# A change to a kernel

A Trainium2 kernel in Tile for eight cores. Each change is traced through the code before it is run; then its result is given, and at the end why.

## The inputs

From the reference program:

~~~python
kernel_name = 'mk_conv_seq_d2_conv_nchw512_3912d8'
~~~

The reference program's inputs, by name, type and shape, before any split over the cores:

~~~text
x: bfloat16 [8, 512, 32, 32]
L0_conv_Wq: bfloat16 [512, 512]
L0_conv_bq: bfloat16 [512]
L0_conv_Wk: bfloat16 [512, 512]
L0_conv_bk: bfloat16 [512]
L0_conv_Wv: bfloat16 [512, 512]
L0_conv_bv: bfloat16 [512]
L0_conv_Wo: bfloat16 [512, 512]
L0_conv_bo: bfloat16 [512]
L0_conv_Wsp: bfloat16 [8, 512]
L0_conv_bsp: bfloat16 [8]
L0_conv_Wse1: bfloat16 [32, 512]
L0_conv_bse1: bfloat16 [32]
L0_conv_Wse2: bfloat16 [512, 32]
L0_conv_bse2: bfloat16 [512]
L0_conv_gamma: bfloat16 [512]
L0_conv_beta: bfloat16 [512]
L1_conv_PE: bfloat16 [32, 32, 32]
L1_conv_Wq: bfloat16 [256, 512]
L1_conv_bq: bfloat16 [256]
L1_conv_Wk: bfloat16 [256, 512]
L1_conv_bk: bfloat16 [256]
L1_conv_Wv: bfloat16 [512, 512]
L1_conv_bv: bfloat16 [512]
L1_conv_W1: bfloat16 [512, 512]
L1_conv_b1: bfloat16 [512]
L1_conv_W2: bfloat16 [512, 512]
L1_conv_b2: bfloat16 [512]
~~~

## The kernel

This version passes the check below.

~~~python
import math
import numpy as np
from concourse import mybir
BF = mybir.dt.bfloat16
F32 = mybir.dt.float32
AF = mybir.ActivationFunctionType
OP = mybir.AluOpType
AX = mybir.AxisListType
NT = 8
CT = 4
H = 8
def input_shard_spec():
    return {"x": (("core_a", "core_b", "hbm"), None, None, None)}
def _pool_tables():
    n = np.arange(1024)
    r, c = n // 32, n % 32
    pm = np.zeros((1024, 49), np.float32)
    up = np.zeros((49, 1024), np.float32)
    for i in range(7):
        r0, r1 = math.floor(i * 32 / 7), math.ceil((i + 1) * 32 / 7)
        for j in range(7):
            c0, c1 = math.floor(j * 32 / 7), math.ceil((j + 1) * 32 / 7)
            pm[(r >= r0) & (r < r1) & (c >= c0) & (c < c1), i * 7 + j] = 1.0
    cell = (r * 7 // 32) * 7 + (c * 7 // 32)
    up[cell, n] = 1.0
    return pm, up
def kernel(tc, ins, outs):
    nc = tc.nc
    out = outs[0]
    pm_np, up_np = _pool_tables()
    import ml_dtypes
    pm_d = nc.inline_tensor(np.ascontiguousarray(pm_np.reshape(8, 128, 49).transpose(1, 0, 2)), name="pm_tab")
    up_d = nc.inline_tensor(up_np.astype(ml_dtypes.bfloat16), name="up_tab")
    id_d = nc.inline_tensor(np.eye(128).astype(ml_dtypes.bfloat16), name="id_tab")
    rep_d = nc.inline_tensor(np.tile(np.eye(32), (1, 4)).astype(ml_dtypes.bfloat16), name="rep_tab")
    from contextlib import ExitStack
    with ExitStack() as es:
        cp = es.enter_context(tc.sbuf_pool(name="const", bufs=1))
        wp = es.enter_context(tc.sbuf_pool(name="work", bufs=1))
        ep = es.enter_context(tc.sbuf_pool(name="epool", bufs=6))
        sp = es.enter_context(tc.sbuf_pool(name="small", bufs=2))
        ps_s = es.enter_context(tc.psum_pool(name="ps_s", bufs=2))
        ps_av = es.enter_context(tc.psum_pool(name="ps_av", bufs=1))
        ps_pj = es.enter_context(tc.psum_pool(name="ps_pj", bufs=2))
        xs = cp.tile([128, CT, 1024], BF, name="xs", tag="tA")
        xin = ins["x"].rearrange("b (t p) h w -> p (b t) (h w)", p=128)
        for t in range(CT):
            (nc.sync if t % 2 == 0 else nc.scalar).dma_start(out=xs[:, t, :], in_=xin[:, t, :])
        ident = cp.tile([128, 128], BF, name="ident")
        nc.scalar.dma_start(out=ident[:], in_=id_d[:, :])
        vecs = [
            ("L0_conv_bq", 4), ("L0_conv_bk", 4), ("L0_conv_bv", 4), ("L0_conv_bse2", 4),
            ("L0_conv_gamma", 4), ("L0_conv_beta", 4), ("L1_conv_b1", 4), ("L1_conv_b2", 4),
            ("L1_conv_bq", 2), ("L1_conv_bk", 2),
        ]
        nrow = sum(k for _, k in vecs)
        vrow = cp.tile([nrow, 128], BF, name="vrow")
        col = {}
        o = 0
        for name, k in vecs:
            nc.gpsimd.dma_start(out=vrow[o:o + k, :], in_=ins[name].rearrange("(k p) -> k p", p=128))
            col[name] = o
            o += k
        wsp = cp.tile([8, 512], BF, name="wsp")
        nc.gpsimd.dma_start(out=wsp[:], in_=ins["L0_conv_Wsp"][:, :])
        wse2 = cp.tile([128, CT, 32], BF, name="wse2")
        nc.gpsimd.dma_start(out=wse2[:], in_=ins["L0_conv_Wse2"].rearrange("(t p) j -> p t j", p=128))
        wse1 = cp.tile([32, 512], BF, name="wse1")
        nc.gpsimd.dma_start(out=wse1[:], in_=ins["L0_conv_Wse1"][:, :])
        bse1 = cp.tile([32, 1], BF, name="bse1")
        nc.gpsimd.dma_start(out=bse1[:], in_=ins["L0_conv_bse1"].rearrange("(p f) -> p f", f=1))
        rows = cp.tile([1, 512 * 3 + 8], BF, name="rows")
        for i, nm in enumerate(["L0_conv_bv", "L0_conv_bo", "L1_conv_bv"]):
            nc.gpsimd.dma_start(out=rows[:, 512 * i:512 * (i + 1)], in_=ins[nm].rearrange("(o f) -> o f", o=1))
        nc.gpsimd.dma_start(out=rows[:, 1536:1544], in_=ins["L0_conv_bsp"].rearrange("(o f) -> o f", o=1))
        pm = cp.tile([128, NT, 49], F32, name="pm")
        nc.gpsimd.dma_start(out=pm[:], in_=pm_d[:, :, :])
        up = cp.tile([49, 1024], BF, name="up")
        nc.gpsimd.dma_start(out=up[:], in_=up_d[:, :])
        rep = cp.tile([32, 128], BF, name="rep")
        nc.gpsimd.dma_start(out=rep[:], in_=rep_d[:, :])
        pe = cp.tile([32, 1024], BF, name="pe")
        nc.gpsimd.dma_start(out=pe[:], in_=ins["L1_conv_PE"].rearrange("d h w -> d (h w)"))
        wT = {}
        for nm in ["L0_conv_Wq", "L0_conv_Wk", "L0_conv_Wv", "L0_conv_Wo", "L1_conv_Wq", "L1_conv_Wk",
                   "L1_conv_Wv", "L1_conv_W1", "L1_conv_W2"]:
            ro = ins[nm].shape[0]
            w = cp.tile([128, CT, ro], BF, name="wT_" + nm)
            nc.sync.dma_start_transpose(out=w[:, :, :], in_=ins[nm][:, :])
            wT[nm] = w
        ones = cp.tile([1, 512], BF, name="ones")
        nc.vector.memset(ones[:], 1.0)
        vt_ps = ps_pj.tile([128, 512], BF, tag="pj")
        nc.tensor.transpose(vt_ps[:, 0:nrow], vrow[:, :], ident[0:nrow, 0:nrow])
        vcol = cp.tile([128, nrow], F32, name="vcol")
        nc.vector.tensor_copy(vcol[:], vt_ps[:, 0:nrow])
        w_ps = ps_pj.tile([128, 512], BF, tag="pj")
        for t in range(CT):
            nc.tensor.transpose(w_ps[:, t * 8:t * 8 + 8], wsp[:, t * 128:(t + 1) * 128], ident[0:8, 0:8])
            nc.tensor.transpose(w_ps[:, 64 + t * 32:64 + (t + 1) * 32], wse1[:, t * 128:(t + 1) * 128], ident[0:32, 0:32])
        wspT = cp.tile([128, CT, 8], BF, name="wspT")
        nc.vector.tensor_copy(wspT[:], w_ps[:, 0:32].rearrange("p (t k) -> p t k", t=CT))
        wse1T = cp.tile([128, CT, 32], BF, name="wse1T")
        nc.vector.tensor_copy(wse1T[:], w_ps[:, 64:192].rearrange("p (t k) -> p t k", t=CT))
        w2_ps = ps_pj.tile([128, 512], BF, tag="pj")
        for t in range(CT):
            nc.tensor.transpose(w2_ps[0:32, t * 128:(t + 1) * 128], wse2[:, t, :], ident[:, :])
        wse2T = cp.tile([32, 512], BF, name="wse2T")
        nc.vector.tensor_copy(wse2T[:], w2_ps[0:32, :])
        psum_x = cp.tile([128, CT], F32, name="psum_x")
        junk = wp.tile([128, 1024], BF, name="junk")
        for t in range(CT):
            if t % 2 == 0:
                nc.vector.tensor_reduce(psum_x[:, t:t + 1], xs[:, t, :], AX.X, OP.add)
            else:
                nc.scalar.activation(junk[:], xs[:, t, :], AF.Copy, accum_out=psum_x[:, t:t + 1])
        pooled = cp.tile([128, CT], BF, name="pooled")
        nc.vector.tensor_scalar(pooled[:], psum_x[:], 1.0 / 1024, None, OP.mult)
        h1_ps = ps_pj.tile([128, 512], F32, tag="pj")
        for t in range(CT):
            nc.tensor.matmul(h1_ps[0:32, 0:1], wse1T[:, t, :], pooled[:, t:t + 1], start=t == 0, stop=t == CT - 1)
        h1 = cp.tile([32, 1], BF, name="h1")
        nc.vector.tensor_scalar(h1[:], h1_ps[0:32, 0:1], bse1[:], 0.0, OP.add, OP.max)
        cw_ps = ps_pj.tile([128, 512], F32, tag="pj")
        for t in range(CT):
            nc.tensor.matmul(cw_ps[:, t:t + 1], wse2T[:, t * 128:(t + 1) * 128], h1[:], start=True, stop=True)
        cw = cp.tile([128, CT], F32, name="cw")
        b = col["L0_conv_bse2"]
        nc.vector.tensor_tensor(cw[:], cw_ps[:, 0:CT], vcol[:, b:b + CT], OP.add)
        nc.scalar.activation(cw[:], cw[:], AF.Tanh, scale=0.5)
        nc.vector.tensor_scalar(cw[:], cw[:], 0.5, 0.5, OP.mult, OP.add)
        xf = cp.tile([128, CT, 1024], BF, name="xf", tag="txf")
        for t in range(CT):
            nc.vector.tensor_scalar(xf[:, t, :], xs[:, t, :], cw[:, t:t + 1], None, OP.mult)
        xmean = cp.tile([128, CT], BF, name="xmean")
        nc.vector.tensor_tensor(xmean[:], pooled[:], cw[:], OP.mult)
        sp_ps = ps_pj.tile([128, 512], F32, tag="pj")
        for n in range(NT):
            for t in range(CT):
                nc.tensor.matmul(sp_ps[:, n * 8:n * 8 + 8], xs[:, t, n * 128:(n + 1) * 128], wspT[:, t, :],
                                 start=(n == 0 and t == 0), stop=False, skip_group_check=True)
            nc.tensor.matmul(sp_ps[:, n * 8:n * 8 + 8], ones[:, 0:128], rows[:, 1536:1544],
                             start=False, stop=True, skip_group_check=True)
        th = cp.tile([128, 64], F32, name="th")
        nc.scalar.activation(th[:], sp_ps[:, 0:64], AF.Tanh, scale=0.5)
        mg_ps = ps_pj.tile([128, 512], F32, tag="pj")
        for n in range(NT):
            nc.tensor.matmul(mg_ps[0:49, 0:8], pm[:, n, :], th[:, n * 8:n * 8 + 8], start=n == 0, stop=n == NT - 1)
        mgb = cp.tile([49, 8], BF, name="mgb")
        nc.vector.tensor_scalar(mgb[:], mg_ps[0:49, 0:8], 0.0, None, OP.is_gt)
        mt_ps = ps_pj.tile([128, 512], F32, tag="pj")
        for n in range(NT):
            nc.tensor.matmul(mt_ps[:, n * 8:n * 8 + 8], up[:, n * 128:(n + 1) * 128], mgb[:], start=True, stop=True)
        mtok = cp.tile([128, NT, H], F32, name="mtok")
        nc.vector.tensor_copy(mtok[:], mt_ps[:, 0:64].rearrange("p (n h) -> p n h", n=NT))
        minv = cp.tile([128, NT, H], F32, name="minv")
        nc.vector.tensor_scalar(minv[:], mtok[:], -1.0, 1.0, OP.mult, OP.add)
        mrow = cp.tile([8, 1024], BF, name="mrow")
        for c in range(2):
            mr_ps = ps_pj.tile([128, 512], F32, tag="pj")
            nc.tensor.matmul(mr_ps[0:8, :], mgb[:], up[:, c * 512:(c + 1) * 512], start=True, stop=True)
            nc.vector.tensor_scalar(mrow[:, c * 512:(c + 1) * 512], mr_ps[0:8, :], -1.0, 1.0, OP.mult, OP.add)
        qk = {}
        qd = {}
        for nm in "qk":
            qk[nm] = cp.tile([128, CT, 1024], BF, name=f"{nm}0", tag=f"t{nm}")
            qd[nm] = cp.tile([128, CT, 1024], BF, name=f"{nm}0d", tag=f"t{nm}d")
        def proj_qk0(t):
            for nm, w, bn in (("q", "L0_conv_Wq", "L0_conv_bq"), ("k", "L0_conv_Wk", "L0_conv_bk")):
                for c in range(2):
                    p = ps_pj.tile([128, 512], F32, tag="pj")
                    for ct in range(CT):
                        nc.tensor.matmul(p[:], wT[w][:, ct, t * 128:(t + 1) * 128], xf[:, ct, c * 512:(c + 1) * 512],
                                         start=ct == 0, stop=ct == CT - 1)
                    bc = col[bn] + t
                    nc.vector.tensor_scalar(qk[nm][:, t, c * 512:(c + 1) * 512], p[:], vcol[:, bc:bc + 1], None, OP.add)
                for j in range(2):
                    nc.sync.dma_start(out=qd[nm][64 * j:64 * j + 64, t, :], in_=qk[nm][64 - 64 * j:128 - 64 * j, t, :])
        v0 = cp.tile([128, NT, H, 66], BF, name="v0", tag="tv")
        def proj_v0(m):
            p = ps_pj.tile([128, 512], F32, tag="pj")
            for ct in range(CT):
                nc.tensor.matmul(p[:], xf[:, ct, m * 128:(m + 1) * 128], wT["L0_conv_Wv"][:, ct, :], start=ct == 0, stop=False)
            nc.tensor.matmul(p[:], ones[:, 0:128], rows[:, 0:512], start=False, stop=True)
            mb = mtok[:, m, :].unsqueeze(2).to_broadcast([128, H, 64])
            nc.vector.tensor_tensor(v0[:, m, :, 0:64], p[:].rearrange("p (h d) -> p h d", h=H), mb, OP.mult)
            nc.vector.tensor_copy(v0[:, m, :, 64:65], mtok[:, m, :].unsqueeze(2))
        proj_qk0(0)
        for m in range(NT):
            proj_v0(m)
        mv = cp.tile([128, CT, 8], BF, name="mv")
        nc.vector.memset(mv[:], 0.0)
        mv_ps = ps_pj.tile([128, 512], F32, tag="pj")
        for t in range(CT):
            for ct in range(CT):
                nc.tensor.matmul(mv_ps[:, t:t + 1], wT["L0_conv_Wv"][:, ct, t * 128:(t + 1) * 128], xmean[:, ct:ct + 1],
                                 start=ct == 0, stop=ct == CT - 1)
        for t in range(CT):
            for j in range(2):
                b = col["L0_conv_bv"] + t
                nc.vector.tensor_tensor(mv[64 * j:64 * j + 64, t, 2 * t + j:2 * t + j + 1], mv_ps[64 * j:64 * j + 64, t:t + 1],
                                        vcol[64 * j:64 * j + 64, b:b + 1], OP.add)
        u_ps = ps_pj.tile([128, 512], F32, tag="pj")
        for ct in range(CT):
            nc.tensor.matmul(u_ps[0:8, :], mv[:, ct, :], wT["L0_conv_Wo"][:, ct, :], start=ct == 0, stop=ct == CT - 1)
        u = cp.tile([8, 512], BF, name="u")
        nc.vector.tensor_copy(u[:], u_ps[0:8, :])
        at = cp.tile([128, NT, 512], BF, name="at", tag="tA")
        for h in range(H):
            t, j = divmod(h, 2)
            r0, r1 = 64 * j, 64 - 64 * j
            av = ps_av.tile([128, 2, 512], F32, tag="av")
            for m in range(NT):
                s = ps_s.tile([128, 1024], F32, tag="s")
                ms = slice(m * 128, (m + 1) * 128)
                nc.tensor.matmul(s[:, 0:512], qk["k"][r0:r0 + 64, t, ms], qk["q"][r0:r0 + 64, t, 0:512], start=True, stop=True)
                nc.tensor.matmul(s[:, 512:1024], qd["k"][r1:r1 + 64, t, ms], qd["q"][r1:r1 + 64, t, 512:1024], start=True, stop=True)
                e = ep.tile([128, 1024], BF, tag="e")
                nc.scalar.activation(e[:], s[:], AF.Exp, scale=0.125)
                for n in range(NT):
                    nc.tensor.matmul(av[:, n // 4, (n % 4) * 65:(n % 4) * 65 + 65], e[:, n * 128:(n + 1) * 128], v0[:, m, h, 0:65],
                                     start=(m == 0 and n % 4 == 0), stop=m == NT - 1, skip_group_check=True)
            avv = av[:, :, 0:260].rearrange("p b (n d) -> p b n d", n=4)
            den = sp.tile([128, NT], F32, tag="den")
            nc.vector.tensor_tensor(den[:].rearrange("p (b n) -> p b n", b=2), avv[:, :, :, 64],
                                    minv[:, :, h].rearrange("p (b n) -> p b n", b=2), OP.add)
            nc.vector.reciprocal(den[:], den[:])
            nc.vector.tensor_tensor(den[:], den[:], mtok[:, :, h], OP.mult)
            nc.vector.tensor_tensor(
                at[:, :, h * 64:(h + 1) * 64].rearrange("p (b n) d -> p b n d", b=2), avv[:, :, :, 0:64],
                den[:].rearrange("p (b n) -> p b n", b=2).unsqueeze(3).to_broadcast([128, 2, 4, 64]), OP.mult)
            if j == 0 and t < 3:
                proj_qk0(t + 1)
        X1 = cp.tile([128, CT, 1024], BF, name="X1")
        atT = cp.tile([128, CT, 1024], BF, name="atT", tag="tk")
        yn = cp.tile([128, NT, 512], BF, name="yn", tag="tq")
        def transpose_block(src, dst, half, ct, evac):
            p = ps_pj.tile([128, 512], BF, tag="pj")
            for n in range(4):
                nc.tensor.transpose(p[:, n * 128:(n + 1) * 128], src[:, half * 4 + n, ct * 128:(ct + 1) * 128], ident[:])
            evac(dst[:, ct, half * 512:(half + 1) * 512], p[:])
        for half in range(2):
            for ct in range(CT):
                transpose_block(at, atT, half, ct,
                                lambda d, p, ct=ct: (nc.vector.tensor_copy(d, p) if ct % 2 else nc.scalar.copy(d, p)))
            for n in range(half * 4, half * 4 + 4):
                ns = slice(n * 128, (n + 1) * 128)
                y = ps_pj.tile([128, 512], F32, tag="pj")
                nc.tensor.matmul(y[:], ones[:, 0:128], rows[:, 512:1024], start=True, stop=False, skip_group_check=True)
                nc.tensor.matmul(y[:], mrow[:, ns], u[:], start=False, stop=False, skip_group_check=True)
                for ct in range(CT):
                    nc.tensor.matmul(y[:, ct * 128:(ct + 1) * 128], xf[:, ct, ns], ident[:], start=False, stop=False, skip_group_check=True)
                for ct in range(CT):
                    nc.tensor.matmul(y[:], atT[:, ct, ns], wT["L0_conv_Wo"][:, ct, :], start=False, stop=ct == CT - 1, skip_group_check=True)
                st = sp.tile([128, 6], F32, tag="st")
                nc.vector.bn_stats(st[:], y[:])
                mvv = sp.tile([128, 2], F32, tag="mvv")
                nc.vector.bn_aggr(mvv[:], st[:])
                rs = sp.tile([128, 1], F32, tag="rs")
                ex = sp.tile([128, 1], F32, tag="ex")
                nc.gpsimd.memset(ex[:], -0.5)
                nc.vector.tensor_scalar(rs[:], mvv[:, 1:2], 1e-5, None, OP.add)
                nc.gpsimd.tensor_tensor(rs[:], rs[:], ex[:], OP.pow)
                nc.vector.tensor_scalar(yn[:, n, :], y[:], mvv[:, 0:1], rs[:], OP.subtract, OP.mult)
            for ct in range(CT):
                g = col["L0_conv_gamma"] + ct
                bt = col["L0_conv_beta"] + ct
                transpose_block(yn, X1, half, ct,
                                lambda d, p, g=g, bt=bt, ct=ct: (
                                    nc.vector.tensor_scalar(d, p, vcol[:, g:g + 1], vcol[:, bt:bt + 1], OP.mult, OP.add)
                                    if ct % 2 else nc.scalar.activation(d, p, AF.Identity, bias=vcol[:, bt:bt + 1], scale=vcol[:, g:g + 1])))
        q1 = {}
        q1d = {}
        for nm in "qk":
            q1[nm] = cp.tile([128, 2, 1024], BF, name=f"{nm}1")
            q1d[nm] = cp.tile([128, 2, 1024], BF, name=f"{nm}1d")
        def proj_qk1(t):
            for nm, w, bn in (("q", "L1_conv_Wq", "L1_conv_bq"), ("k", "L1_conv_Wk", "L1_conv_bk")):
                for c in range(2):
                    cs = slice(c * 512, (c + 1) * 512)
                    p = ps_pj.tile([128, 512], F32, tag="pj")
                    nc.tensor.matmul(p[:], rep[:], pe[:, cs], start=True, stop=False)
                    for ct in range(CT):
                        nc.tensor.matmul(p[:], wT[w][:, ct, t * 128:(t + 1) * 128], X1[:, ct, cs], start=False, stop=ct == CT - 1)
                    bc = col[bn] + t
                    nc.vector.tensor_scalar(q1[nm][:, t, cs], p[:], vcol[:, bc:bc + 1], None, OP.add)
                for j in range(2):
                    nc.sync.dma_start(out=q1d[nm][64 * j:64 * j + 64, t, :], in_=q1[nm][64 - 64 * j:128 - 64 * j, t, :])
        v1 = cp.tile([128, NT, 512], BF, name="v1", tag="txf")
        for t in range(2):
            proj_qk1(t)
        for m in range(NT):
            p = ps_pj.tile([128, 512], F32, tag="pj")
            for ct in range(CT):
                nc.tensor.matmul(p[:], X1[:, ct, m * 128:(m + 1) * 128], wT["L1_conv_Wv"][:, ct, :], start=ct == 0, stop=False)
            nc.tensor.matmul(p[:], ones[:, 0:128], rows[:, 1024:1536], start=False, stop=True)
            nc.vector.tensor_copy(v1[:, m, :], p[:])
        o1 = cp.tile([128, NT, 512], BF, name="o1", tag="tqd")
        sc1 = 1.0 / math.sqrt(32.0)
        for h in range(H):
            t, j = divmod(h, 4)
            r0 = 32 * j
            r1 = (r0 + 64) % 128
            av = ps_av.tile([128, 2, 512], F32, tag="av")
            for m in range(NT):
                s = ps_s.tile([128, 1024], F32, tag="s")
                ms = slice(m * 128, (m + 1) * 128)
                nc.tensor.matmul(s[:, 0:512], q1["k"][r0:r0 + 32, t, ms], q1["q"][r0:r0 + 32, t, 0:512], start=True, stop=True, tile_position=(r0, 0))
                nc.tensor.matmul(s[:, 512:1024], q1d["k"][r1:r1 + 32, t, ms], q1d["q"][r1:r1 + 32, t, 512:1024], start=True, stop=True, tile_position=(r1, 0))
                e = ep.tile([128, 1024], BF, tag="e")
                sm = sp.tile([128, 1], F32, tag="sm", bufs=8)
                nc.scalar.activation(e[:], s[:], AF.Exp, scale=sc1, accum_out=sm[:])
                nc.vector.reciprocal(sm[:], sm[:])
                vn = sp.tile([128, 64], BF, tag="vn", bufs=8)
                nc.vector.tensor_scalar(vn[:], v1[:, m, h * 64:(h + 1) * 64], sm[:], None, OP.mult)
                for n in range(NT):
                    nc.tensor.matmul(av[:, 0, n * 64:(n + 1) * 64], e[:, n * 128:(n + 1) * 128], vn[:],
                                     start=(m == 0 and n == 0), stop=m == NT - 1, skip_group_check=True)
            nc.vector.tensor_copy(o1[:, :, h * 64:(h + 1) * 64], av[:, 0, :].rearrange("p (n d) -> p n d", n=NT))
        oT = cp.tile([128, CT, 1024], BF, name="oT", tag="tkd")
        hm = cp.tile([128, CT, 1024], BF, name="hm", tag="tv")
        fin = cp.tile([128, CT, 1024], BF, name="fin")
        for half in range(2):
            hs = slice(half * 512, (half + 1) * 512)
            for ct in range(CT):
                transpose_block(o1, oT, half, ct,
                                lambda d, p, ct=ct: (nc.vector.tensor_copy(d, p) if ct % 2 else nc.scalar.copy(d, p)))
            for oc in range(CT):
                p = ps_pj.tile([128, 512], F32, tag="pj")
                for ct in range(CT):
                    nc.tensor.matmul(p[:], wT["L1_conv_W1"][:, ct, oc * 128:(oc + 1) * 128], oT[:, ct, hs], start=ct == 0, stop=ct == CT - 1)
                b = col["L1_conv_b1"] + oc
                nc.scalar.activation(hm[:, oc, hs], p[:], AF.Mish, bias=vcol[:, b:b + 1])
            for oc in range(CT):
                p = ps_pj.tile([128, 512], F32, tag="pj")
                for ct in range(CT):
                    nc.tensor.matmul(p[:], wT["L1_conv_W2"][:, ct, oc * 128:(oc + 1) * 128], hm[:, ct, hs], start=ct == 0, stop=ct == CT - 1)
                b = col["L1_conv_b2"] + oc
                nc.vector.scalar_tensor_tensor(fin[:, oc, hs], p[:], vcol[:, b:b + 1], X1[:, oc, hs], OP.add, OP.add)
        for half in range(2):
            hs = slice(half * 512, (half + 1) * 512)
            snd = cp.tile([128, CT * 512], BF, name=f"snd{half}", tag="tk")
            nc.vector.tensor_copy(snd[:].rearrange("p (t n) -> p t n", t=CT), fin[:, :, hs])
            every = cp.tile([128, 8, CT * 512], BF, name=f"every{half}", tag="every")
            with tc.collective(replica_groups=[list(range(8))], shared_outs=[every[:]], sems=1) as cc:
                (recv,) = cc.sems
                inc = cc.remote_dma_broadcast_einops(every[:], snd[:], remote_sem=recv, repeat="R p f -> S p R f")
                cc.wait_inc(recv, inc, acquire=[every[:]])
            for r in range(8):
                (nc.sync if r % 2 else nc.scalar).dma_start(
                    out=out[r].rearrange("(t p) h w -> p t (h w)", p=128)[:, :, hs],
                    in_=every[:, r, :].rearrange("p (t n) -> p t n", t=CT))
~~~

## The check

Each version is built for the chip and then run in the instruction-level simulator with its race detector on. The run must end, and the outputs must be finite and agree with the reference within bounds. A version can fail by a data race, a semaphore race, a deadlock, NaN or inf, wrong values, a read of memory that it has not written, or a refusal by the build. The simulator fills memory that was never written with NaN and refuses most reads of bytes that still belong to an earlier tile. Tile gives a tile its slot at its first write; tiles of one tag take their slots in the order in which the code first writes them, while other ready work may be reordered; a deadlock over slots is found when the kernel is built. The race detector takes semaphore waits and drains, with what follows from them, as order. Queue order serves between TensorE's matmuls and transposes, except in the row-tile case below; on another engine it does not order a compute instruction's write after an earlier compute instruction's read, whatever the distance. It also counts as data races, when nothing orders them, two engines on one PSUM bank and 32-partition quadrant, reads included; two matmuls from different row tiles of one tiling mode into one bank and quadrant; and two Pool instructions in which different Q7 cores both read or both write the same 16 partitions, the cores being counted from each operand's start partition. A wait on an engine's compute instruction covers its earlier compute instructions. Most reads of SBUF or PSUM bytes last written under another tensor's name are refused, padding included.

## Change 1, to the kernel above

~~~diff
--- before.py
+++ after.py
@@ -1,6 +1,7 @@
 import math
 import numpy as np
 from concourse import mybir
+from concourse.libnrt import PhysicalAddress, get_dma_mask_from_physical, logical_to_physical_core_id
 BF = mybir.dt.bfloat16
 F32 = mybir.dt.float32
 AF = mybir.ActivationFunctionType
@@ -24,6 +25,29 @@
     cell = (r * 7 // 32) * 7 + (c * 7 // 32)
     up[cell, n] = 1.0
     return pm, up
+def gather_half(tc, cc, recv, fin, half, out):
+    nc = tc.nc
+    hs = slice(half * 512, (half + 1) * 512)
+    for arm in tc.SwitchCoreId([mybir.EngineType.Pool, mybir.EngineType.SP], n=256):
+        rank = arm.logical % 8
+        if rank == 0:
+            if half == 0:
+                cc.wait_entry_barrier(synchronizes=[recv[:]])
+            inc = 0
+            for r in range(1, 8):
+                src = logical_to_physical_core_id(arm.logical + r, arm.node_id_4, trn_type="TRN2")
+                inc += bin(get_dma_mask_from_physical(src, arm.pa.phys)).count("1")
+            cc.wait_inc(cc.sems[half], inc, acquire=[recv[:, half]])
+            for r in range(8):
+                nc.sync.dma_start(
+                    out=out[r].rearrange("(t p) h w -> p t (h w)", p=128)[:, :, hs],
+                    in_=fin[:, half] if r == 0 else recv[:, half, r - 1, :, :])
+        else:
+            dst = logical_to_physical_core_id(arm.logical - rank, arm.node_id_4, trn_type="TRN2")
+            pa = PhysicalAddress.from_phys(dst, node_id=arm.node_id_4)
+            cc.remote_dma(
+                recv[:, half, rank - 1].rearrange("p t n -> p (t n)"), fin[:, half].rearrange("p t n -> p (t n)"), remote_sem=cc.sems[half], pid=pa.pnc, routing_id=pa.rid,
+                dma_engine_mask=get_dma_mask_from_physical(arm.pa.phys, dst))
 def kernel(tc, ins, outs):
     nc = tc.nc
     out = outs[0]
@@ -37,7 +61,7 @@
     with ExitStack() as es:
         cp = es.enter_context(tc.sbuf_pool(name="const", bufs=1))
         wp = es.enter_context(tc.sbuf_pool(name="work", bufs=1))
-        ep = es.enter_context(tc.sbuf_pool(name="epool", bufs=6))
+        ep = es.enter_context(tc.sbuf_pool(name="epool", bufs=4))
         sp = es.enter_context(tc.sbuf_pool(name="small", bufs=2))
         ps_s = es.enter_context(tc.psum_pool(name="ps_s", bufs=2))
         ps_av = es.enter_context(tc.psum_pool(name="ps_av", bufs=1))
@@ -319,34 +343,24 @@
             nc.vector.tensor_copy(o1[:, :, h * 64:(h + 1) * 64], av[:, 0, :].rearrange("p (n d) -> p n d", n=NT))
         oT = cp.tile([128, CT, 1024], BF, name="oT", tag="tkd")
         hm = cp.tile([128, CT, 1024], BF, name="hm", tag="tv")
-        fin = cp.tile([128, CT, 1024], BF, name="fin")
-        for half in range(2):
-            hs = slice(half * 512, (half + 1) * 512)
-            for ct in range(CT):
-                transpose_block(o1, oT, half, ct,
-                                lambda d, p, ct=ct: (nc.vector.tensor_copy(d, p) if ct % 2 else nc.scalar.copy(d, p)))
-            for oc in range(CT):
-                p = ps_pj.tile([128, 512], F32, tag="pj")
+        fin = cp.tile([128, 2, CT, 512], BF, name="fin")
+        recv = cp.tile([128, 2, 7, CT, 512], BF, name="recv", tag="every")
+        with tc.collective(replica_groups=[list(range(8))], shared_outs=[recv[:]], sems=2) as cc:
+            for half in range(2):
+                hs = slice(half * 512, (half + 1) * 512)
                 for ct in range(CT):
-                    nc.tensor.matmul(p[:], wT["L1_conv_W1"][:, ct, oc * 128:(oc + 1) * 128], oT[:, ct, hs], start=ct == 0, stop=ct == CT - 1)
-                b = col["L1_conv_b1"] + oc
-                nc.scalar.activation(hm[:, oc, hs], p[:], AF.Mish, bias=vcol[:, b:b + 1])
-            for oc in range(CT):
-                p = ps_pj.tile([128, 512], F32, tag="pj")
-                for ct in range(CT):
-                    nc.tensor.matmul(p[:], wT["L1_conv_W2"][:, ct, oc * 128:(oc + 1) * 128], hm[:, ct, hs], start=ct == 0, stop=ct == CT - 1)
-                b = col["L1_conv_b2"] + oc
-                nc.vector.scalar_tensor_tensor(fin[:, oc, hs], p[:], vcol[:, b:b + 1], X1[:, oc, hs], OP.add, OP.add)
-        for half in range(2):
-            hs = slice(half * 512, (half + 1) * 512)
-            snd = cp.tile([128, CT * 512], BF, name=f"snd{half}", tag="tk")
-            nc.vector.tensor_copy(snd[:].rearrange("p (t n) -> p t n", t=CT), fin[:, :, hs])
-            every = cp.tile([128, 8, CT * 512], BF, name=f"every{half}", tag="every")
-            with tc.collective(replica_groups=[list(range(8))], shared_outs=[every[:]], sems=1) as cc:
-                (recv,) = cc.sems
-                inc = cc.remote_dma_broadcast_einops(every[:], snd[:], remote_sem=recv, repeat="R p f -> S p R f")
-                cc.wait_inc(recv, inc, acquire=[every[:]])
-            for r in range(8):
-                (nc.sync if r % 2 else nc.scalar).dma_start(
-                    out=out[r].rearrange("(t p) h w -> p t (h w)", p=128)[:, :, hs],
-                    in_=every[:, r, :].rearrange("p (t n) -> p t n", t=CT))
+                    transpose_block(o1, oT, half, ct,
+                                    lambda d, p, ct=ct: (nc.vector.tensor_copy(d, p) if ct % 2 else nc.scalar.copy(d, p)))
+                for oc in range(CT):
+                    p = ps_pj.tile([128, 512], F32, tag="pj")
+                    for ct in range(CT):
+                        nc.tensor.matmul(p[:], wT["L1_conv_W1"][:, ct, oc * 128:(oc + 1) * 128], oT[:, ct, hs], start=ct == 0, stop=ct == CT - 1)
+                    b = col["L1_conv_b1"] + oc
+                    nc.scalar.activation(hm[:, oc, hs], p[:], AF.Mish, bias=vcol[:, b:b + 1])
+                for oc in range(CT):
+                    p = ps_pj.tile([128, 512], F32, tag="pj")
+                    for ct in range(CT):
+                        nc.tensor.matmul(p[:], wT["L1_conv_W2"][:, ct, oc * 128:(oc + 1) * 128], hm[:, ct, hs], start=ct == 0, stop=ct == CT - 1)
+                    b = col["L1_conv_b2"] + oc
+                    nc.vector.scalar_tensor_tensor(fin[:, half, oc, :], p[:], vcol[:, b:b + 1], X1[:, oc, hs], OP.add, OP.add)
+                gather_half(tc, cc, recv, fin, half, out)
~~~

### Trace

1. The diff, hunk by hunk.
   - An import of `PhysicalAddress`, `get_dma_mask_from_physical` and `logical_to_physical_core_id`.
   - A new `gather_half`: a per-core switch over Pool and SP; rank 0 waits and stores, ranks 1 to 7 send. It touches `recv`, `fin`, `cc.sems[half]` and `out`.
   - `epool` goes from 6 to 4 slots (tag `e`).
   - `fin` becomes `[128, 2, CT, 512]`; `recv` `[128, 2, 7, CT, 512]` takes tag `every`; `snd0/1` and `every0/1` go.
   - One collective with two semaphores now surrounds the final transposes and the W1/W2 projections, calling `gather_half` after each half.

2. Space. `recv` takes 2*7*4*512*2 = 57344 bytes per partition; `every` took 32768. `epool` falls from 12288 to 8192. The total is near the limit, so it is added up, padded to 32 bytes.
   - From `tA` to `pe`: 8192+256+256+1024+256+1024+32+3104+1568+2048+256+2048 = 20064.
   - Weights: seven of 4096 and two of 2048 = 32768, giving 52832.
   - `ones` 1024, `vcol` 160, `wspT` 64, `wse1T` 256, `wse2T` 1024, four small tiles 128: 55488.
   - `txf` 8192, `xmean` 32, `th` 256, `mgb` 32, `mtok` and `minv` 512, `mrow` 2048: 66560.
   - `tq`, `tk`, `tqd`, `tkd` 32768, `tv` 8448, `mv` 64, `u` 1024: 108864.
   - `X1` 8192, `q1`/`q1d` 16384, `fin` 8192, `recv` 57344: 198976.
   - `junk` 2048, `epool` 8192, `small` 320+256+1024 = 1600: 210816.
   
   The Trainium skill's SBUF page leaves about 208 KiB usable, which is 212992. The sum fits by about 2,000 bytes. With six `e` slots it would be 214912 and would not fit, so the cut to four goes with the growth.

3. Can four `e` slots deadlock? Each `e` is written by one Exp and read by the eight `av` matmuls of the same trip. At m = 4 the slot of m = 0 is needed, and its readers depend only on `e`, the values and the one `av` slot. None of them needs a later `e`. It costs overlap and no more.

4. `fin` layout. The writer is `fin[:, half, oc, :]`, shape [128, 512], against `p[:]` [128, 512] and `X1[:, oc, hs]`. For half 0, oc 0 to 3 fill 0..2047 of the row; half 1 fills 2048..4095. The send takes `fin[:, half]` flattened to [128, 2048], contiguous, after all four writes in code order. PSUM supplies one tensor input and SBUF the other, with an fp32 column scalar: legal on VectorE. `hm[:, oc, hs]` and `oT` keep their indices, so the projections compute the same values.

5. Receive indices. Rank 1 writes `recv[:, half, 0]`, rank 4 writes index 3, rank 7 index 6. Seven destinations of 2048 elements are disjoint within a half, and halves are disjoint. The root reads r = 0 from `fin[:, half]`, r = 1 from index 0, r = 7 from index 6. Source [128, 4, 512] matches the output view `p t (h w)` cut at `hs`. Each output batch is therefore its rank's, as in the former broadcast.

6. Semaphore count. Does the root wait for exactly what the senders post? For r = 1 to 7 it adds the bit count of `get_dma_mask_from_physical(src, arm.pa.phys)`, with `src` from `arm.logical + r`. The sender passes `get_dma_mask_from_physical(arm.pa.phys, dst)`, with `dst` from `arm.logical - rank`. For logical 3: rank 3, dst logical 0, and the root's r = 3 term has the same (source, destination) pair. The Trainium skill's DMA page says a DMA's engines each post an increment after their data. That the remote helper posts one per mask bit is not printed; the expression is consistent on that reading. The sum needs all seven senders, so no partial group reaches it. Half 1 uses `cc.sems[1]`, so an early second-half send cannot feed the first wait.

7. Can a sender write before the root is ready? `recv` is declared in `shared_outs`, and the collective is opened before any send. `cc.wait_entry_barrier(synchronizes=[recv[:]])` stands in the root's half 0 arm, where there is no send to carry such a wait. `recv` alone holds tag `every`, with no previous tenant. How a send waits on the ready signals inside `remote_dma` is left out. On the printed lines the bytes have no earlier local reader or writer that a send could overtake.

8. Does the root read before arrival? `cc.wait_inc(..., acquire=[recv[:, half]])` names the very region read by the following `nc.sync.dma_start` lines. Tile records the acquire as an access and generates the waits to SP. The stores of half 0 read `fin[:, 0]` while half 1 writes `fin[:, 1]`: disjoint bytes. Neither half of `fin` nor of `recv` is written again, so no later overwrite of a source arises.

9. Deadlock. Senders never wait on data from the root beyond entry. The root's Pool and SP block in half 0 until seven sends land. Half 1 of the root needs TensorE, ScalarE and VectorE, none of them in the switch's engine list; the senders' half 0 does not depend on it. No cycle appears.

10. Transposes against remote writes. The hang page's condition concerns crossbar transposes in flight with remote data. The `dma_start_transpose` calls feed the first projections, long before `fin` exists locally, and the root's weights are loaded before its own collective is reached. The writes all run inward to rank 0 and form no cycle of data sends.

11. Output coverage. Ranks 1 to 7 no longer store anything to `out`; only rank 0 does. In the earlier code every core stored all eight batches. Whether the check compares every core's copy is not printed: the kernel has an input spec and no output spec. On rank 0 all eight batches and both halves (columns 0..511 and 512..1023) are written. The printed lines do not make the missing stores a failure, but this is the largest uncertainty.

12. Weighing. Space closes in bytes, indices and counts agree, and the semaphores are separate. The riskiest new access is the root's read of `recv`, closed by `wait_inc` with `acquire=[recv[:, half]]`. What remains is the output on the other ranks and builder behaviour inside the switch. The forecast is a pass, with moderate confidence.

Verdict before the run: it passes the check (chance of passing: 66 in 100).

### Result

The version passed the check.

## Why change 1 passed

A near version read memory that it had not written, or went out of bounds:

~~~text
concourse.bass_interp.WorkerFailure: Worker process crashed during simulation: 7 (exit code 1)
Worker 7 raised RuntimeError: Attempt to read data for sbuf tensor recv_2899 (id: 360) accessed memory that's uninitialized
~~~

From that version to this one:

~~~diff
--- before.py
+++ after.py
@@ -26,8 +26,8 @@
     up[cell, n] = 1.0
     return pm, up
-def gather_half(tc, cc, recv, fin, half):
+def gather_half(tc, cc, recv, fin, half, out):
     nc = tc.nc
     hs = slice(half * 512, (half + 1) * 512)
-    for arm in tc.SwitchCoreId([mybir.EngineType.Pool], n=256):
+    for arm in tc.SwitchCoreId([mybir.EngineType.Pool, mybir.EngineType.SP], n=256):
         rank = arm.logical % 8
         if rank == 0:
@@ -39,4 +39,8 @@
                 inc += bin(get_dma_mask_from_physical(src, arm.pa.phys)).count("1")
             cc.wait_inc(cc.sems[half], inc, acquire=[recv[:, half]])
+            for r in range(8):
+                nc.sync.dma_start(
+                    out=out[r].rearrange("(t p) h w -> p t (h w)", p=128)[:, :, hs],
+                    in_=fin[:, half] if r == 0 else recv[:, half, r - 1, :, :])
         else:
             dst = logical_to_physical_core_id(arm.logical - rank, arm.node_id_4, trn_type="TRN2")
@@ -360,7 +364,3 @@
                     b = col["L1_conv_b2"] + oc
                     nc.vector.scalar_tensor_tensor(fin[:, half, oc, :], p[:], vcol[:, b:b + 1], X1[:, oc, hs], OP.add, OP.add)
-                gather_half(tc, cc, recv, fin, half)
-                for r in range(8):
-                    (nc.sync if r % 2 else nc.scalar).dma_start(
-                        out=out[r].rearrange("(t p) h w -> p t (h w)", p=128)[:, :, hs],
-                        in_=fin[:, half] if r == 0 else recv[:, half, r - 1, :, :])
+                gather_half(tc, cc, recv, fin, half, out)
~~~

The easiest place to break is the set of cores that read `recv`. Only rank 0's `recv` is a target: the other arm sends to `recv[:, half, rank - 1]` on `dst`, core `arm.logical - rank`. On ranks 1 to 7 nothing writes their own `recv`. Here all eight stores of a half stand inside `if rank == 0:`, behind `cc.wait_inc(cc.sems[half], inc, acquire=[recv[:, half]])`; the `nc.sync.dma_start` there needs SP, which the switch list now names.

In the near version the stores followed the `gather_half` call, on every core. Worker 7 then read a `recv` that no core had filled, and the message says so: "sbuf tensor recv_2899 ... accessed memory that's uninitialized". A wait could not have saved it: the join pads the other arms up to the largest count, so the dependent read goes ahead and finds nothing written. Which store it was, the message does not say.

The deciding rule is the check's own (no read of memory that the version has not written), with the code showing who writes. On rank 0, `wait_inc` executes nothing itself. The acquire makes the later `recv` reads wait, and the seven sends cover indices 0 to 6 of each half.

The trace in hindsight. The forecast was right. Steps 5 and 8 decided it for rank 0, and step 11 saw that only rank 0 stores, but treated this as the largest doubt; it is in fact the protection, since the other cores' `recv` is never filled. Step 9 is false in "The root's Pool and SP block in half 0 until seven sends land": `wait_inc` holds no engine, and the first SP store reads `fin`; only stores that read `recv` wait. The byte totals of step 2 recount correctly, 210816 of about 212,800. Step 6 rested on an unprinted helper and step 7 on left-out lines of `remote_dma`. Step 10's claim about when the root's collective is reached was a guess. Two of its other statements are false: the `dma_start_transpose` loop also loads the `L1_conv` weights, with `W1` and `W2` used just before `fin`, so it does not feed only the first projections; and the hang page counts remote writes that only raise a semaphore as well as data, so "no cycle of data sends" does not settle its condition. The pass settles the output coverage and the mask count for this check, nothing about the chip.

To carry over. When a broadcast to all cores becomes a gather to one, check that every read of the receive buffer sits in the arm of the core that is the target: on the others the buffer is unwritten, and no wait changes that.
